# A change to a kernel

A Trainium2 kernel in raw Bass. Each change is traced through the code before it is run; then its result is given, and at the end why.

## The inputs

From the reference program:

~~~python
kernel_name = 'mk_seq_preln_d1_jaxref_r8_ea6a46'
_drawn_inputs = setup_inputs
def setup_inputs(seed: int=0):
    np.random.seed(seed)
    _w = jnp.asarray
    def _L0_attn_setup():
        import jax, jax.numpy as jnp
        import numpy as np
        NQ, NKV, HD, SW = (32, 8, 64, 64)
        QM = NQ // NKV
        def _rope_tables(L):
            inv_freq = (1.0 / 1024.0) ** jnp.linspace(0.0, 1.0, HD // 4)
            inv_freq = jnp.concatenate([inv_freq, jnp.zeros(HD // 4)])
            theta = jnp.arange(L, dtype=jnp.float32)[:, None] * inv_freq[None, :]
            return (jnp.cos(theta), jnp.sin(theta))
        def _apply_rope(x, cos, sin):
            x1, x2 = jnp.split(x, 2, axis=-1)
            return jnp.concatenate([x1 * cos + x2 * sin, -x1 * sin + x2 * cos], axis=-1)
        key = jax.random.key(seed)
        k1, k2, k3 = jax.random.split(key, 3)
        B, L, D = (1, 256, 256)
        x = jax.random.normal(k1, (B, L, D), jnp.float32)
        W_qkv = jax.random.normal(k2, (D, (NQ + 2 * NKV) * HD), jnp.float32) * 0.02
        W_out = jax.random.normal(k3, (NQ * HD, D), jnp.float32) * 0.02
        s = jnp.zeros((1, NKV, QM), jnp.float32)
        return {'x': x, 'W_qkv': W_qkv, 'W_out': W_out, 's': s}
    _L0_attn_in = _L0_attn_setup()
    def _L0_ffn_setup():
        import math
        import jax, jax.numpy as jnp
        import numpy as np
        NUM_EXPERTS = 8
        TOP_K = 2
        CAP_FACTOR = 1.25
        D_MODEL = 256
        D_HIDDEN = 1024
        B, S = (4, 256)
        key = jax.random.key(seed)
        ks = jax.random.split(key, 6)
        x = jax.random.normal(ks[0], (B, S, D_MODEL), dtype=jnp.float32)
        gating_w = jax.random.normal(ks[1], (D_MODEL, NUM_EXPERTS), dtype=jnp.float32) * (1.0 / math.sqrt(D_MODEL))
        w1 = jax.random.normal(ks[2], (NUM_EXPERTS, D_MODEL, D_HIDDEN), dtype=jnp.float32) * (1.0 / math.sqrt(D_MODEL))
        b1 = jnp.zeros((NUM_EXPERTS, D_HIDDEN), dtype=jnp.float32)
        w2 = jax.random.normal(ks[3], (NUM_EXPERTS, D_HIDDEN, D_MODEL), dtype=jnp.float32) * (1.0 / math.sqrt(D_HIDDEN))
        b2 = jnp.zeros((NUM_EXPERTS, D_MODEL), dtype=jnp.float32)
        return {'x': x, 'gating_w': gating_w, 'w1': w1, 'b1': b1, 'w2': w2, 'b2': b2}
    _L0_ffn_in = _L0_ffn_setup()
    _d = {'L0_attn_x': _L0_attn_in['x'], 'L0_attn_W_qkv': _L0_attn_in['W_qkv'], 'L0_attn_W_out': _L0_attn_in['W_out'], 'L0_attn_s': _L0_attn_in['s'], 'L0_ffn_gating_w': _L0_ffn_in['gating_w'], 'L0_ffn_w1': _L0_ffn_in['w1'], 'L0_ffn_b1': _L0_ffn_in['b1'], 'L0_ffn_w2': _L0_ffn_in['w2'], 'L0_ffn_b2': _L0_ffn_in['b2']}
    _x0 = _d['L0_attn_x']
    _d['L0_attn_x'] = jax.random.normal(jax.random.fold_in(jax.random.key(seed), 1), (4, 512, 256), dtype=_x0.dtype)
    del _x0
    return _d
def setup_inputs(seed=0):
    import zlib
    import numpy as np
    out = dict(_drawn_inputs(seed))
    spreads = {'L0_attn_s': (0.0, 0.1), 'L0_ffn_b1': (0.0, 0.1), 'L0_ffn_b2': (0.0, 0.1)}
    factors = {}
    for name, (base, spread) in spreads.items():
        noise = np.random.default_rng([zlib.crc32(name.encode()), seed]).standard_normal(out[name].shape)
        drawn = base * np.exp(spread * noise) if base else spread * noise
        out[name] = jnp.asarray(drawn.astype(out[name].dtype))
    for name, factor in factors.items():
        out[name] = (out[name] * factor).astype(out[name].dtype)
    return out
~~~

## The kernel

This version passes the check below. Parts that the changes do not touch are left out, as marked.

~~~python
from contextlib import ExitStack
import concourse.bass as bass
from concourse import mybir
from concourse.alu_op_type import AluOpType as ALU
F32 = mybir.dt.float32
F32R = mybir.dt.float32r
U32 = mybir.dt.uint32
ACT = mybir.ActivationFunctionType
AX = mybir.AxisListType.X
P = 128
B, L, D = 4, 512, 256
T = B * L
TILES = T // P
TPB = L // P
KC = D // P
NKV, QM, HD = 8, 4, 64
NQ = NKV * QM
GROUPS = B * NKV
BAND = 64
GW = QM * HD + 2 * HD
RH = HD // 4
PAIRS = QM // 2
UNITS = QM * TPB
E, HID, CAP, TOPK = 8, 1024, 640, 2
HC = HID // P
SLOTT = CAP // P
HALF = CAP // 2
# ... lines 28 to 30 left out
NOWHERE = 1.0e6
ROW = D + 1 + E
RING = 6
BLK = 32
# ... lines 35 to 37 left out
CHUNKS = 3
def moe_layer(nc, x, w_qkv, w_out, sink, gate_w, w1, b1, w2, b2, rope, out):
    ctx = ExitStack()
    with ctx:
# ... lines 42 to 44 left out
        def sem(name):
            return ctx.enter_context(nc.semaphore(name))
        def sb(name, shape, dt=F32, c=ctx):
            return c.enter_context(nc.sbuf_tensor(name, shape, dt))
        banks = [ctx.enter_context(nc.psum_tensor(f"bank{i}", [P, 512], F32)) for i in range(8)]
        FFN2 = banks[3:8]
        PV, SCORE, PROJ = banks[0:4], banks[4:7], banks[7]
# ... lines 52 to 59 left out
        x_sb = sb("x_sb", [P, TILES, D])
# ... lines 61 to 71 left out
        gate_sb = sb("gate_sb", [P, KC, BLK])
        xn2 = sb("xn2", [P, TPB, ROW])
        x2T = sb("x2T", [P, TPB * KC, P])
        before_r = sb("before_r", [P, P], F32R)
        ones_r = sb("ones_r", [P, P], F32R)
        iota8 = sb("iota8", [P, E], U32)
        norm_bias = sb("norm_bias", [P, TPB])
        gate_cols = sb("gate_cols", [P, E])
        mean_part = sb("mean_part", [P, TPB, E])
        logits = sb("logits", [P, TPB, E])
        gates = sb("gates", [P, TPB, E])
        gate_sum = sb("gate_sum", [P, TPB])
        top_val = sb("top_val", [P, TPB, 8])
        top_idx = sb("top_idx", [P, TPB, 8], U32)
        top_sum = sb("top_sum", [P, TPB])
        top_exp = sb("top_exp", [P, TPB, TOPK])
        neg_top = sb("neg_top", [P, TPB])
        onehot = sb("onehot", [P, TPB, TOPK, E])
        chosen = sb("chosen", [P, TPB, E], F32R)
        slot_base = sb("slot_base", [P, E])
        batch_total = sb("batch_total", [P, E])
        prefix = sb("prefix", [P, TPB, E])
        picked = sb("picked", [P, TPB, TOPK, E])
        slot_end = sb("slot_end", [P, TPB, TOPK])
        slot_f = sb("slot_f", [P, TPB, TOPK])
# ... lines 97 to 102 stand in the diff
        s_w_lo = sem("s_w_lo")
        s_v_out = sem("s_v_out")
        s_v_in = [sem(f"s_v_in{i}") for i in range(2)]
        s_recip_out = sem("s_recip_out")
        s_recip_in = sem("s_recip_in")
        s_wo_in = [sem(f"s_wo_in{i}") for i in range(2)]
        s_sink_in = sem("s_sink_in")
        s_small_in = sem("s_small_in")
        s_gate_in = sem("s_gate_in")
        s_b1_in = sem("s_b1_in")
        s_b2_in = sem("s_b2_in")
        s_old_in = sem("s_old_in")
        s_slot_numbers = sem("s_slot_numbers")
        s_select = sem("s_select")
        s_last_hi = sem("s_last_hi")
        s_last_lo = sem("s_last_lo")
        s_pool = sem("s_pool")
        s_pool2 = sem("s_pool2")
        s_ln = sem("s_ln")
# ... lines 122 to 211 left out
        w_raw = [sb(f"w_raw{i}", [P, KC, GW], c=actx) for i in range(2)]
        w_hi = [sb(f"w_hi{i}", [P, KC, GW], F32R, c=actx) for i in range(2)]
        w_lo = [sb(f"w_lo{i}", [P, KC, GW], F32R, c=actx) for i in range(2)]
        xcur = [sb(f"xcur{i}", [P, 2, KC, L], F32R, c=actx) for i in range(2)]
        chunk_sb = [sb(f"chunk_sb{i}", [P, L], c=actx) for i in range(CHUNKS)]
        swap_sb = [sb(f"swap_sb{i}", [P, L], c=actx) for i in range(CHUNKS)]
        rope_sb = sb("rope_sb", [P, 2, L], c=actx)
        qk_st = [sb("qk_st0", [P, PAIRS + 1, L], c=actx)]
        wo_sb = sb("wo_sb", [P, NKV * 2, D], c=actx)
        MASK_W = 2 * L - P
        mask = sb("mask", [P, MASK_W], c=actx)
        sink_neg = sb("sink_neg", [P, NQ], c=actx)
        y_sb = [sb(f"y_sb{i}", [P, 2, D], c=actx) for i in range(2)]
        v_next = sb("v_next", [P, TPB, HD], c=actx)
        qk_st.append(sb("qk_st1", [P, PAIRS + 1, L], c=actx))
# ... lines 227 to 239 left out
        ones, before = recip_wide[:, 0, 0:P], heads_sb[:, 0, 0:P]
# ... lines 241 to 245 left out
        w1_hi = sb("w1_hi", [P, KC, HID], F32R, c=mctx)
        sb("behind_w1_hi", [P, 512], c=mctx)
        w1_raw = sb("w1_raw", [P, KC, HID], c=mctx)
        w1_lo = sb("w1_lo", [P, KC, HID], F32R, c=mctx)
# ... lines 250 to 256 left out
        slots_hi = sb("slots_hi", [P, KC * CAP], F32R, c=mctx)
        slots_lo = sb("slots_lo", [P, KC * CAP], F32R, c=mctx)
# ... lines 259 to 280 left out
        x_rows = x.rearrange("b (t p) d -> p (b t) d", p=P)
# ... lines 282 to 289 left out
        PV_AT, at = {}, 0
        for n, blocks in [(20, 5), (22, 5), (24, 6)]:
            PV_AT[n] = range(at, at + blocks)
            at += blocks
# ... lines 294 to 302 left out
        def all_periods(eng, step, route, ahead):
            for g in range(GROUPS + 1):
                done = g // NKV - 1
                for n in range(UNITS):
# ... lines 307 to 314 left out
                    if 0 <= done < B - 1:
                        route((g % NKV) * UNITS + n, done, False)
# ... lines 317 to 373 left out
        def slot_bank(e, c):
            return SCORE[c] if e == 0 else banks[c]
        def chunk_cols(c):
            return slice(QM * HD, GW) if c == KV else slice((c - Q01) * P, (c - Q01) * P + P)
        block = ctx.enter_context(nc.Block())
        @block.sync
        def _(sp):
            for t in range(TPB):
                sp.dma_start(x_sb[:, t, :], x_rows[:, t, :]).then_inc(s_tile_in[t], 16)
            QW, KW = NQ * HD, NKV * HD
            w_rows = w_qkv.rearrange("(c p) n -> p c n", p=P)
            def load_w(g, j):
                if later(g - 1):
                    sp.wait_ge(s_w_lo, g - 1)
                k = g % NKV
                sp.dma_start(w_raw[j][:, :, 0:QM * HD],
                             w_rows[:, :, bass.ds(k * (QM * HD), QM * HD)]).then_inc(s_w_in[j], 16)
                sp.dma_start(w_raw[j][:, :, QM * HD:QM * HD + HD],
                             w_rows[:, :, bass.ds(k * HD + QW, HD)]).then_inc(s_w_in[j], 16)
                sp.dma_start(w_raw[j][:, :, QM * HD + HD:GW],
                             w_rows[:, :, bass.ds(k * HD + (QW + KW), HD)]).then_inc(s_w_in[j], 16)
            def swap_halves(g, c):
                q = g * CHUNKS + c
                sp.wait_ge(s_chunk_out, q + 1)
                for base in (0,) if c == KV else (0, HD):
                    for to, of in ((0, HD // 2), (HD // 2, 0)):
                        sp.dma_start(swap_sb[c][base + to:base + to + RH, :],
                                     chunk_sb[c][base + of:base + of + RH, :]).then_inc(s_swapped[c], 16)
            def k_twice(g, j):
                sp.wait_ge(s_rot, g * CHUNKS + 1)
                sp.dma_start(qk_st[j][HD:P, PAIRS, :], qk_st[j][0:HD, PAIRS, :]).then_inc(s_k_twice, 16)
# ... lines 405 to 407 left out
                    sp.wait_ge(s_v_in[(g - 1) % 2], ((g - 1) // 2 + 1) * (16 * QUADS))
                sp.dma_start(v_rows, v_next[:, :, :].rearrange("p t d -> p (t d)")).then_inc(s_v_out, 16)
            def v_in(g, j):
                sp.wait_ge(s_v_out, g * 16 + 16)
                if later(g - 1):
                    sp.wait_ge(s_pv, g - 1 + 1)
                for a in range(QUADS):
                    sp.dma_start(v_quads[j][a * BLK:(a + 1) * BLK, :, :],
                                 v_rows.rearrange("(c j) n -> j c n", j=BLK)).then_inc(s_v_in[j], 16)
            def recip_out(g):
                sp.wait_ge(s_recip, g + 1)
                if g > 0:
                    sp.wait_ge(s_recip_in, g * 32)
                sp.dma_start(recip_rows, recip_t[:, :]).then_inc(s_recip_out, 16)
            def recip_spread(g):
                sp.wait_ge(s_recip_out, g * 16 + 16)
                if later(2 * g):
                    sp.wait_ge(s_heads, 2 * g + 1)
                for p in range(PAIRS):
# ... lines 427 to 433 stand in the diff
            sp.wait_ge(s_const, 2)
            sp.dma_start(gate_sb[:, :, 0:E], gate_w.rearrange("(c p) e -> p c e", p=P)).then_inc(s_gate_in, 16)
            load_w(1, 1)
            swap_halves(0, Q23)
# ... lines 438 to 443 stand in the diff
                             x_sb[:, b * TPB:(b + 1) * TPB, :]).then_inc(s_out_init, 16)
            for g in range(GROUPS - 1):
                if g > 0:
                    recip_out(g - 1)
                    recip_spread(g - 1)
                swap_halves(g + 1, KV)
                swap_halves(g + 1, Q01)
                k_twice(g + 1, (g + 1) % 2)
                if g + 3 < GROUPS:
                    load_w(g + 3, (g + 3) % 2)
                v_out(g + 1)
                v_in(g + 1, (g + 1) % 2)
                swap_halves(g + 1, Q23)
                if g % NKV == 1 and g > NKV:
                    out_init(g // NKV - 1)
            def slot_rows_of(e):
                return slot_rows[e * CAP:(e + 1) * CAP, :].rearrange("(p j) d -> p j d", j=SLOTT)
            def slots_in(e):
                if e > 1:
# ... lines 463 to 482 left out
                         b2.rearrange("(a e) d -> a (e d)", a=1).partition_broadcast(P)
                         .rearrange("p a n -> p (a n)")).then_inc(s_b2_in, 16)
            weights_in(1)
            sp.wait_ge(s_scattered, 16 * TILES * TOPK)
            slots_in(1)
            sp.wait_ge(s_slots_turned, 3)
            slots_in(0)
            for e in range(2, E):
                slots_in(e)
                weights_in(e)
            sp.wait_ge(s_added, E * SLOTT * 16)
        @block.gpsimd
        def _(pool):
            steps = [0]
            def own(ins):
                steps[0] += 1
                ins.then_inc(s_pool, 1)
                pool.wait_ge(s_pool, steps[0])
# ... lines 501 to 511 stand in the diff
                    pool.wait_ge(s_proj, (g - 1) * CHUNKS)
                if g > 1:
                    nc.gpsimd.tensor_copy(w_hi[j][:, :, :], w_raw[j][:, :, :]).then_inc(s_w_hi, 1)
                pool.wait_ge(s_w_hi, g + 1)
                if g == 0:
                    pool.wait_ge(s_norm, TPB)
                    for c in (KV, Q01, Q23):
                        nc.gpsimd.tensor_tensor(w_lo[j][:, :, chunk_cols(c)], w_raw[j][:, :, chunk_cols(c)],
                                                w_hi[j][:, :, chunk_cols(c)].bitcast(F32),
                                                ALU.subtract).then_inc(s_w_lo if c == Q23 else s_w_first, 1)
# ... lines 522 to 528 stand in the diff
                                   channel_multiplier=1, allow_small_or_imprecise_dtypes=True))
            pool.sem_inc(s_ahead, 1)
            nc.gpsimd.memset(ones[:, :], 1.0).then_inc(s_pool2, 1)
            nc.gpsimd.iota(iota8[:, :], pattern=[[1, E]], base=0, channel_multiplier=0)
            nc.gpsimd.iota(slot_base[:, :], pattern=[[CAP, E]], base=0, channel_multiplier=0,
                           allow_small_or_imprecise_dtypes=True)
            nc.gpsimd.memset(before[:, :], 1.0).then_inc(s_pool2, 1)
            pool.wait_ge(s_pool2, 2)
            nc.gpsimd.affine_select(out=before[:, :], in_=before[:, :], compare_op=ALU.is_gt, fill=0.0, base=0,
                                    pattern=[[1, P]], channel_multiplier=-1).then_inc(s_pool2, 1)
            nc.gpsimd.tensor_copy(ones_r[:, :], ones[:, :])
            pool.wait_ge(s_pool2, 3)
            nc.gpsimd.tensor_copy(before_r[:, :], before[:, :]).then_inc(s_const, 1)
            split(0, 0, 0)
            before_group = steps[0]
            ROT_STEPS = 2
            def rotate(g, j, c):
                q = g * CHUNKS + c
                rows = slice(0, HD) if c == KV else slice(0, P)
                pool.wait_ge(s_chunk_out, q + 1)
                pool.wait_ge(s_swapped[c], g * 32 if c == KV else g * 64 if c == Q01 else (g + 1) * 64)
                if c == KV and g > 1:
                    pool.wait_ge(s_scores, (g - 1) * UNITS)
                straight, swapped = chunk_sb[c][rows, :], swap_sb[c][rows, :]
                base = before_group + (q - Q23) * ROT_STEPS
                nc.gpsimd.tensor_tensor(straight, straight, rope_sb[rows, 0, :], ALU.mult).then_inc(s_pool, 1)
                nc.gpsimd.tensor_tensor(swapped, swapped, rope_sb[rows, 1, :], ALU.mult).then_inc(s_pool, 1)
                pool.wait_ge(s_pool, base + 2)
                if q == Q23:
                    pool.wait_ge(s_rot, Q23)
                nc.gpsimd.tensor_tensor(qk_st[j][rows, PAIRS if c == KV else c - Q01, :], straight, swapped,
                                        ALU.add).then_inc(s_rot, 1)
            pool.wait_ge(s_small_in, 16)
            def pool_step(n, g, j):
# ... lines 563 to 567 left out
                if n == SINK_AT:
                    pool.wait_ge(s_neg_max, g * UNITS + UNITS)
                    nc.gpsimd.tensor_tensor(
                        sink_arg[:, :].rearrange("p (c t h) -> p c t h", c=PAIRS, h=2),
                        neg_max[j][:, :].rearrange("p (c t h) -> p c t h", c=PAIRS, h=2),
                        sink_neg[:, (g % NKV) * QM:(g % NKV + 1) * QM].rearrange("p (c h) -> p c h", h=2).unsqueeze(2)
                        .broadcast_to([P, PAIRS, TPB, 2]), ALU.subtract).then_inc(s_sink_arg, 1)
# ... lines 575 to 580 left out
                if n == RESIDUAL_AT and g < GROUPS - 1:
                    for i, odd in enumerate(ODD_ORDER):
# ... lines 583 to 585 left out
                        t = (g // NKV) * TPB + odd
                        nc.gpsimd.tensor_tensor(x_sb[:, t:t + 3:2, :], x_sb[:, t:t + 3:2, :], y_sb[odd][:, :, :],
# ... lines 588 to 602 left out
            def pool_route(r, b, last):
# ... lines 604 to 613 left out
                if r == IDS_AT:
                    if b > 0:
                        pool.wait_ge(s_scattered, b * (16 * TPB * TOPK))
                    nc.gpsimd.iota(xn2[:, :, D:D + 1].bitcast(U32), pattern=[[P, TPB], [0, 1]], base=b * L,
                                   channel_multiplier=1).then_inc(s_ids, 1)
                for c in SCATTER_AT.get(r, ()):
                    if not last:
                        pool.wait_ge(s_recip_in, ((b + 1) * NKV + r // UNITS) * 32)
# ... lines 622 to 653 left out
            def add_rows(e):
# ... lines 655 to 657 left out
                for s in range(SLOTT):
                    pool.wait_ge(s_expert_sb, e * SLOTT + s + 1)
                    nc.gpsimd.indirect_dma_start(
                        out_tokens, bass.IndirectOffsetOnAxis(ap=slots[e % 2][:, s, D:D + 1].bitcast(U32), axis=0),
# ... lines 662 to 666 left out
        def _(act):
# ... lines 668 to 672 left out
            def norm_hi(n):
                act.wait_ge(s_norm_turned, n + 1)
                if n // TPB > 1:
                    act.wait_ge(s_proj, (n // TPB - 1) * NKV * CHUNKS)
                nc.scalar.activation(xT_part(n, 0), norm_bank(n)[:, 0:D].rearrange("p (c q) -> p c q", c=KC),
# ... lines 678 to 707 left out
                        act.wait_ge(s_residual, 2 * g - 1)
                    nc.scalar.activation(y_sb[1][:, 1, :], PV[3][:, 0:D], ACT.Copy).then_inc(s_y_first_out, 1)
                if n == Y_OUT_AT and g < GROUPS - 1:
                    act.wait_ge(s_y, 2 * g + 2 + 1)
                    nc.scalar.activation(y_sb[1][:, 0, :], PV[1][:, 0:D], ACT.Copy).then_inc(s_y_out, 1)
                    if later(g):
                        act.wait_ge(s_residual, 2 * g)
                    for second in range(2):
                        ins = nc.scalar.activation(y_sb[0][:, second, :], PV[2 * second][:, 0:D], ACT.Copy)
                    ins.then_inc(s_y_out, 1)
                if n == SINK_AT:
                    act.wait_ge(s_sink_arg, g + 1)
                    if later(g):
                        act.wait_ge(s_denom, g)
                    nc.scalar.activation(sink_exp[:, :], sink_arg[:, :], ACT.Exp).then_inc(s_sink_exp, 1)
            def w_high(j):
                act.wait_ge(s_w_in[j], 48)
                nc.scalar.activation(w_hi[j][:, :, :], w_raw[j][:, :, :], ACT.Copy).then_inc(s_w_hi, 1)
            def spread(rows):
# ... lines 727 to 732 stand in the diff
            w_high(0)
            act.wait_ge(s_const, 2)
            nc.scalar.activation(sink_exp[:, 0:1], identity[:, 0:1], ACT.Exp)
            for n in range(TPB):
                norm_hi(n)
            w_high(1)
            act.wait_ge(s_proj, KV + 1)
            nc.scalar.activation(spread(chunk_sb[KV][HD:P, :]), taken(PV[3][HD:P, :]), ACT.Copy).then_inc(s_chunk_out, 1)
            act.wait_ge(s_proj, Q01 + 1)
            for h in (0, HD):
                for to, of in ((h, h + HD // 2), (h + HD // 2, h)):
                    ins = nc.scalar.activation(spread(swap_sb[Q01][to:to + HD // 2, :]), taken(PROJ[of:of + HD // 2, :]),
                                               ACT.Copy)
            ins.then_inc(s_chunk_out, 1)
            chunk_out(0, Q23)
            v_copy(0)
            def load_x(b):
                act.dma_start(x_sb[:, b * TPB:(b + 1) * TPB, :],
                             x_rows[:, b * TPB:(b + 1) * TPB, :]).then_inc(s_x_in[b], 16)
            def load_wo(k):
                for p in range(PAIRS):
                    act.dma_start(wo_sb[p * HD:(p + 1) * HD, 2 * k:2 * k + 2, :],
                                 w_out.rearrange("(k m d) n -> d k m n", m=QM, d=HD)[:, k, 2 * p:2 * p + 2, :]
                                 ).then_inc(s_wo_in[k % 2], 16)
            def zero_rows(e):
# ... lines 758 to 764 stand in the diff
                    if e == 0:
                        act.wait_ge(s_proj, GROUPS * CHUNKS)
                    if e > 0:
                        act.wait_ge(s_hidden, e * HC)
                ins = nc.scalar.activation(w1_hi[:, kc, :], w1_raw[:, kc, :], ACT.Copy)
                if kc == KC - 1:
                    ins.then_inc(s_w1_hi, 1)
            def w2_split(e, half):
                if half == 0:
                    act.wait_ge(s_w2_in, e * 16 + 32)
                    if e == 0:
                        act.wait_ge(s_rot, GROUPS * CHUNKS)
                    if e > 1:
                        act.wait_ge(s_expert, (e - 1) * SLOTT)
                rows = slice(half * (HC // 2), (half + 1) * (HC // 2))
                ins = nc.scalar.activation(w2_hi[e % 2][:, rows, :], w2_raw[:, rows, :], ACT.Copy)
                if half == 1:
                    ins.then_inc(s_w2_hi, 1)
            def act_ahead(m):
                if m in W1_IN_AT:
                    kc = W1_IN_AT[m]
                    act.wait_ge(s_proj, (B - 1) * NKV * CHUNKS)
                    act.dma_start(w1_raw[:, kc, :], w1[0, kc * P:(kc + 1) * P, :]).then_inc(s_w1_in, 16)
                if m in W2_IN_AT:
                    rows = slice(W2_IN_AT[m] * (HC // 2), (W2_IN_AT[m] + 1) * (HC // 2))
                    act.wait_ge(s_w_lo, GROUPS)
                    if W2_IN_AT[m] == 1:
                        act.wait_ge(s_proj, (GROUPS - 1) * CHUNKS)
                    act.dma_start(w2_raw[:, rows, :],
                                  w2[0].rearrange("(c p) n -> p c n", p=P)[:, rows, :]).then_inc(s_w2_in, 16)
                if m == B1_AT:
                    act.wait_ge(s_b1_turned, 1)
                    nc.scalar.activation(b1_sb[:, :, :], PROJ[:, 0:E * HC].rearrange("p (e c) -> p e c", e=E),
                                         ACT.Copy).then_inc(s_b1, 1)
                if m in W1_HI_AT:
                    w1_split(0, W1_HI_AT[m])
                if m in W2_HI_AT:
# ... lines 802 to 808 stand in the diff
                    zero_rows(m // UNITS - 2)
                if m in LATE_STD_AT:
                    root(1 + LATE_STD_AT[m], LATE_PARTS[LATE_STD_AT[m]])
                if m in LATE_NORM_AT:
                    i = LATE_NORM_AT[m]
                    act.wait_ge(s_late, 1 if i < TPB else 2)
                    act.wait_ge(s_v_out, (LATE_PERIODS[i] + 1) * 16)
                    nc.scalar.activation(xn1, x_sb[:, TPB + i, :], ACT.Identity,
                                         bias=bias_late[:, i:i + 1], scale=rstd_late[:, i:i + 1]).then_inc(s_norm, 1)
                if m in LATE_HI_AT:
                    norm_hi(TPB + LATE_HI_AT[m])
            X2T_LAST = max(X2T_AT)
            def norm2(b, t):
                if t == 0:
                    act.wait_ge(s_rstd, b + 1)
                    if later(b):
                        act.wait_ge(s_scattered, b * (16 * TPB * TOPK))
                nc.scalar.activation(xn2[:, t, 0:D], x_sb[:, b * TPB + t, :], ACT.Identity,
                                     bias=norm_bias[:, t:t + 1], scale=rstd[:, t:t + 1]).then_inc(s_norm2, 1)
            def high_row(b, t):
                nc.scalar.activation(last_hi[:, t, :], x_sb[:, b * TPB + t, :], ACT.Identity,
                                     bias=norm_bias[:, t:t + 1], scale=rstd[:, t:t + 1]).then_inc(s_last_hi, 1)
            def act_route(r, b, last):
                if r == (X2T_LAST + 1 if last else STD_AT):
                    act.wait_ge(s_logits_t, b + 1)
                    nc.scalar.activation(x2T[:, 0, :], logits_bank(last)[:, 0:P], ACT.Copy).then_inc(s_logits_out, 1)
# ... lines 835 to 839 left out
                if r in X2T_AT:
# ... lines 841 to 843 left out
                    nc.scalar.activation(x2T[:, half * 4:half * 4 + 4, :],
# ... lines 845 to 866 left out
            def slots_split(e):
                for c in range(3):
                    act.wait_ge(s_slots_turned, e * 3 + (c + 1))
                    n0, n1 = c * 512, min(KC * CAP, c * 512 + 512)
# ... lines 871 to 904 left out
        def _(dve):
# ... lines 906 to 923 left out
            def layernorm(n, first, tiles):
                for t in range(tiles):
                    dve.wait_ge(s_tile_in[t], 16)
                    ln(nc.vector.bn_stats(stats[:, t, :], x_sb[:, first + t, :]))
# ... lines 928 to 930 left out
            def normalise(n, t):
                nc.vector.tensor_scalar(xn2[:, n % TPB, 0:D], x_sb[:, n, :], mean_var[:, t, 0:1],
                                        rstd[:, t:t + 1], ALU.subtract, ALU.mult).then_inc(s_norm, 1)
            def norm_lo(n):
                dve.wait_ge(s_xT_hi, n + 1)
                nc.vector.tensor_tensor(xT_part(n, 1), norm_bank(n)[:, 0:D].rearrange("p (c q) -> p c q", c=KC),
                                        xT_part(n, 0).bitcast(F32), ALU.subtract).then_inc(s_xT_lo, 1)
            def dve_step(n, g, j):
                if 0 <= n < UNITS:
# ... lines 940 to 942 left out
                    nc.vector.tensor_tensor_reduce(
                        probs[(g * UNITS + n) % RING][:, :], SCORE[SCORE_OF[n // 2][n % 2]][:, :], mask[:, L - P - t * P:2 * L - P - t * P], -SCALE,
                        sink_neg[:, (g % NKV) * QM + h:(g % NKV) * QM + h + 1], ALU.add, ALU.min, neg_max[j][:, n:n + 1]).then_inc(s_neg_max, 1)
# ... lines 946 to 956 left out
                if n == RECIP_AT:
# ... lines 958 to 960 left out
                    nc.vector.reciprocal(recip[:, 0:UNITS].rearrange("p (c h t) -> p c t h", c=PAIRS, h=2),
                                         denom[:, :].rearrange("p (c t h) -> p c t h", c=PAIRS, h=2)
# ... lines 963 to 965 left out
                if n == HEADS_AT:
# ... lines 967 to 970 left out
                    for a in range(QUADS):
                        ins = nc.vector.tensor_tensor(
                            heads_sb[:, a, :].rearrange("p (h t i) -> p h t i", h=2, i=BLK),
                            PV[a][:, 0:2 * P].rearrange("p (h t i) -> p h t i", h=2, i=BLK),
                            recip_wide[:, a, :].rearrange("p (h t i) -> p h t i", h=2, i=BLK), ALU.mult)
                        if a % 2 == 1:
                            ins.then_inc(s_heads, 1)
                if n in LAST_RESIDUAL_AT and g == GROUPS - 1:
                    half = LAST_RESIDUAL_AT[n]
                    t = (B - 1) * TPB + 2 * half
                    dve.wait_ge(s_y, 2 * g + half + 1 + 1)
                    dve.wait_ge(s_residual, 2 * g + half)
                    nc.vector.tensor_tensor(x_sb[:, t:t + 2, :], x_sb[:, t:t + 2, :],
                                            PV[half][:, :].rearrange("p (t d) -> p t d", t=2),
                                            ALU.add).then_inc(s_residual, 1)
                    if half == 1:
                        dve.wait_ge(s_norm2, (B - 1) * TPB)
                        for a in range(TPB):
                            if a % 2 == 0:
                                dve.wait_ge(s_residual, 2 * g + a // 2 + 1)
                            ln(nc.vector.bn_stats(stats[:, a, :], x_sb[:, (B - 1) * TPB + a, :]))
# ... lines 992 to 997 stand in the diff
            for n in range(TPB):
                norm_lo(n)
            dve.wait_ge(s_ahead, 1)
            nc.vector.tensor_scalar(mask_ge[:, :], mask[:, :], 0.0, MASKED, ALU.is_ge, ALU.mult).then_inc(s_mask, 1)
            def spread(rows):
                return rows.rearrange("p (c a i) -> p a c i", a=QUADS, i=BLK)
            def times_cos(c, rows):
                return nc.vector.tensor_tensor(spread(chunk_sb[c][rows, :]),
                                               chunk_bank(c)[rows, :].rearrange("p (a c i) -> p a c i", a=QUADS, i=BLK),
                                               spread(rope_sb[rows, 0, :]), ALU.mult).then_inc(s_turn, 1)
            def rotate_k():
                rows = slice(0, HD)
                dve.wait_ge(s_proj, KV + 1)
                dve.wait_ge(s_const, 2)
                for to, of in ((0, HD // 2), (HD // 2, 0)):
                    nc.vector.tensor_tensor(spread(swap_sb[KV][to:to + HD // 2, :]),
                                            PV[3][of:of + HD // 2, :].rearrange("p (a c i) -> p a c i", a=QUADS, i=BLK),
                                            spread(rope_sb[of:of + HD // 2, 1, :]), ALU.mult).then_inc(s_turn, 1)
                times_cos(KV, rows)
                dve.wait_ge(s_turn, 3)
                nc.vector.tensor_tensor(qk_st[0][HD:P, PAIRS, :], chunk_sb[KV][rows, :], swap_sb[KV][rows, :],
                                        ALU.subtract).then_inc(s_k_twice, 16)
                nc.vector.tensor_tensor(qk_st[0][rows, PAIRS, :], chunk_sb[KV][rows, :], swap_sb[KV][rows, :],
                                        ALU.subtract).then_inc(s_rot, 1)
            def rotate_q():
                dve.wait_ge(s_chunk_out, Q01 + 1)
                times_cos(Q01, slice(0, P))
                nc.vector.tensor_tensor(swap_sb[Q01][:, :], swap_sb[Q01][:, :], rope_sb[:, 1, :], ALU.mult).then_inc(s_turn, 1)
                dve.wait_ge(s_turn, 5)
                nc.vector.tensor_tensor(qk_st[0][:, 0, :], chunk_sb[Q01][:, :], swap_sb[Q01][:, :],
# ... lines 1028 to 1031 left out
            def dve_route(r, b, last):
# ... lines 1033 to 1036 left out
                if r in STATS_AT and not last:
# ... lines 1038 to 1040 left out
                    dve.wait_ge(s_residual, b * (2 * NKV) + (2 * NKV - t % 2))
                    ln(nc.vector.bn_stats(stats[:, t, :], x_sb[:, b * TPB + t, :]))
# ... lines 1043 to 1078 left out
                if r == PLACE_AT:
# ... lines 1080 to 1082 left out
                    ins = nc.vector.tensor_tensor(prefix[:, :, :], count_bank(last)[:, 0:TPB * E].rearrange("p (t e) -> p t e", e=E),
# ... lines 1084 to 1115 left out
                if r == INDICES_AT:
# ... lines 1117 to 1121 left out
                    nc.vector.scalar_tensor_tensor(scatter_idx[:, :].rearrange("p (t c) -> p t c", c=TOPK),
                                                   full[:, :, :], NOWHERE, slot_f[:, :, :],
# ... lines 1124 to 1143 left out
            dve.wait_ge(s_const, 3)
            def dve_ahead(m):
# ... lines 1146 to 1150 left out
                if m in LATE_STATS_AT:
                    i = LATE_STATS_AT[m]
                    dve.wait_ge(s_x_in[1 + i // TPB], 16)
                    ln(nc.vector.bn_stats(stats[:, i, :], x_sb[:, TPB + i, :]))
# ... lines 1155 to 1160 left out
            def slots_split(e):
                for c in range(3):
                    n0, n1 = c * 512, min(KC * CAP, c * 512 + 512)
# ... lines 1164 to 1209 left out
        def _(pe):
            start_ahead(pe, "pe")
            pe.wait_ge(s_const, 2)
            def turn_norm(n):
                pe.wait_ge(s_norm, n + 1)
                for kc in range(KC):
# ... lines 1216 to 1223 left out
            def project(g, j, c):
# ... lines 1225 to 1230 left out
                for kc in range(KC):
                    for m, (part, w) in enumerate([(0, w_hi[j]), (1, w_hi[j]), (0, w_lo[j])]):
                        ins = nc.tensor.matmul(chunk_bank(c, g)[:, :], w[:, kc, chunk_cols(c)], xcur[g // NKV % 2][:, part, kc, :],
                                               start=(kc == 0 and m == 0), stop=(kc == KC - 1 and m == 2))
                ins.then_inc(s_proj, 1)
            def project_pair(g, j, second):
                if second:
                    pe.wait_ge(s_proj_part, g * 2)
                else:
                    pe.wait_ge(s_w_lo, g + 1)
                    pe.wait_ge(s_xT_lo, (g // NKV + 1) * TPB)
# ... lines 1242 to 1244 left out
                for kc in range(KC):
                    for m, (part, w) in enumerate([(0, w_hi[j]), (1, w_hi[j]), (0, w_lo[j])]):
                        for p in range(2):
                            c, rows = (KV, Q01)[(p + second) % 2], slice(p * HD, (p + 1) * HD)
                            ins = nc.tensor.matmul(chunk_bank(c)[:, :], w[rows, kc, chunk_cols(c)],
                                                   xcur[g // NKV % 2][rows, part, kc, :],
                                                   start=(second == 0 and kc == 0 and m == 0),
                                                   stop=(second == 1 and kc == KC - 1 and m == 2))
                            if kc == KC - 1 and m == 2:
                                ins.then_inc((s_proj_part, s_proj)[second], 1)
            def turn_v(g):
                pe.wait_ge(s_chunk_out, g * CHUNKS + (Q01 if g > 0 else KV) + 1)
                if g % NKV == 3 and g > NKV:
                    pe.wait_ge(s_x2T, 2 * (g // NKV))
                if g % NKV == 4 and g > NKV:
                    pe.wait_ge(s_centred, g // NKV)
                if g % NKV == 5 and g > NKV:
                    pe.wait_ge(s_place, g // NKV)
# ... lines 1263 to 1269 left out
            def keep_warm(count, bank, with_rows):
                for _ in range(count):
                    nc.tensor.matmul(bank[:, :], identity[:, :], with_rows, start=True, stop=True)
# ... lines 1273 to 1275 left out
            def old_rows(bank):
                nc.tensor.matmul(slot_bank(0, bank)[:, :], ones_r[:, :], before_r[:, 0:1].broadcast_to([P, 512]),
                                 start=True, stop=False)
                for m in range(bank * 4, min(bank * 4 + 4, KC * SLOTT)):
# ... lines 1280 to 1282 left out
            def pe_step(n, g, j):
                if 0 <= n < UNITS and n % 2 == 0:
# ... lines 1285 to 1293 left out
                    for hh in range(2):
                        half = slice(hh * HD, (hh + 1) * HD)
                        nc.tensor.matmul(SCORE[SCORE_OF[n // 2][hh]][:, :], qk_st[j][half, h // 2, t * P:(t + 1) * P],
                                         qk_st[j][half, PAIRS, :], start=True, stop=True).then_inc(s_scores, 1)
                if n in PV_AT:
# ... lines 1299 to 1314 left out
                    for blk in PV_AT[n]:
                        c, d = divmod(blk, TPB)
                        for a in range(QUADS):
                            rows = slice(a * BLK, (a + 1) * BLK)
                            for p in range(PAIRS):
# ... lines 1320 to 1325 left out
                if g == 0 and n in WARM_AT:
                    pe.wait_ge(s_v_next, 1)
                    keep_warm(1, PV[0], x_sb[:, 0:2, :])
# ... lines 1329 to 1332 left out
                if n in Y_AT:
                    half = Y_AT[n]
                    pe.wait_ge(s_heads, 2 * g + (half if g == GROUPS - 1 else 1) + 1 + 1)
                    if g < NKV and half == 0:
                        pe.wait_ge(s_wo_in[g % 2], (g // 2 + 1) * (16 * PAIRS))
                    if g == GROUPS - 1:
                        for a in (2 * half, 2 * half + 1):
                            for h in range(2):
                                ins = nc.tensor.matmul(
                                    PV[half][:, (a % 2) * D:(a % 2 + 1) * D], heads_sb[:, a, h * P:(h + 1) * P],
                                    wo_sb[:, (g % NKV) * 2 + h, :], start=(h == 0), stop=(h == 1))
                        ins.then_inc(s_y, 1)
                    else:
                        if half == 1:
                            pe.wait_ge(s_y_part, 2 * g + 2)
                        for second in (half, 1 - half):
                            for h in range(2):
                                for p in range(PAIRS):
                                    a, rows = 2 * second + (p + half) % 2, slice(p * HD, (p + 1) * HD)
                                    ins = nc.tensor.matmul(
                                        PV[a][:, 0:D], heads_sb[rows, a, h * P:(h + 1) * P],
                                        wo_sb[rows, (g % NKV) * 2 + h, :],
                                        start=(half == 0 and h == 0), stop=(half == 1 and h == 1))
                                    if h == 1 and half == 0 and second == 1:
                                        ins.then_inc(s_y_part, 1)
                                    if h == 1 and half == 1:
                                        ins.then_inc((s_y, s_y_high)[second], 1)
                if n == TURN_V_AT:
                    turn_v(g)
            keep_warm(3, SCORE[0], swap_sb[0][:, :])
            for n in range(TPB):
                turn_norm(n)
            for c in (KV, Q01, Q23):
                project(0, 0, c)
            pe.wait_ge(s_gate_in, 16)
            pe.wait_ge(s_const, 3)
            pe.wait_ge(s_xT_lo, TPB)
            for kc in range(KC):
# ... lines 1371 to 1376 stand in the diff
                return nc.tensor.matmul(slot_cols(kc, s0, s1), (last_hi, last_lo)[part][:, t, kc * P:(kc + 1) * P],
                                        select[:, t, s0 * P:s1 * P], start=False, stop=stop)
            def pe_route(r, b, last):
                if r == SELECT_AT and last:
                    for t, part in ((0, 0), (1, 0), (0, 1), (2, 0), (1, 1), (3, 0)):
                        if part == 0:
                            pe.wait_ge(s_select, t + 1)
                            pe.wait_ge(s_last_hi, t + 1)
                        else:
                            pe.wait_ge(s_last_lo, t + 1)
                        for i in range(len(SLOT_PIECES)):
                            last_rows(t, part, i)
                    for i in range(len(SLOT_PIECES)):
                        for t in (2, 3):
                            pe.wait_ge(s_last_lo, t + 1)
                            ins = last_rows(t, 1, i, t == 3 and i != 1)
                        if i != 1:
                            ins.then_inc(s_slots_turned, 1)
                if r in TURN_X_AT:
# ... lines 1396 to 1398 left out
                    else:
                        pe.wait_ge(s_chunk_out, (b * NKV + NKV + 3) * CHUNKS + Q01 + 1)
                    if half == 1 and not last:
                        pe.wait_ge(s_x2T, 2 * b + 1)
                    pe.wait_ge(s_residual, b * (2 * NKV) + (2 * NKV - 1 + half if last else 2 * NKV))
                    for t in (2 * half, 2 * half + 1):
                        for kc in range(KC):
                            m = t % 2 * KC + kc
                            ins = nc.tensor.transpose(turned_bank(half, last)[:, m * P:(m + 1) * P],
                                                      x_sb[:, b * TPB + t, kc * P:(kc + 1) * P], identity[:, :])
                    ins.then_inc(s_x_turned, 1)
                if r == LOGITS_AT:
                    if last:
                        pe.wait_ge(s_heads, 2 * GROUPS + 1)
                    else:
                        pe.wait_ge(s_chunk_out, (b * NKV + NKV + 4) * CHUNKS + Q01 + 1)
                    pe.wait_ge(s_x2T, b * 2 + 2)
                    for kc in range(KC):
                        for t in range(TPB):
                            ins = nc.tensor.matmul(logits_bank(last)[t * BLK:(t + 1) * BLK, 0:P], gate_sb[:, kc, :],
                                                   x2T[:, t * KC + kc, :], start=(kc == 0), stop=(kc == KC - 1))
                    ins.then_inc(s_logits_t, 1)
                if r == TURN_LOGITS_AT:
                    pe.wait_ge(s_logits_out, b + 1)
                    nc.tensor.transpose(logits_bank(last)[:, P:2 * P], x2T[:, 0, :], identity[:, :]).then_inc(s_logits, 1)
                    if last:
                        pe.wait_ge(s_b1, 1)
                        keep_warm(2, PROJ, x_sb[:, 0:2, :])
                if r == COUNT_AT:
# ... lines 1428 to 1430 left out
                    else:
                        pe.wait_ge(s_chunk_out, (b * NKV + NKV + 5) * CHUNKS + Q01 + 1)
# ... lines 1433 to 1443 left out
                    if last:
                        keep_warm(1, PROJ, x_sb[:, 0:2, :])
            all_periods(pe, pe_step, pe_route, pe_ahead)
            def turn_slots(e):
# ... lines 1448 to 1450 left out
                for m in range(KC * SLOTT):
# ... lines 1452 to 1454 left out
                    if m % 4 == 3 or m == KC * SLOTT - 1:
                        ins.then_inc(s_slots_turned, 1)
            W1X = [(w1_hi, slots_hi), (w1_hi, slots_lo), (w1_lo, slots_hi)]
            def to_hidden(e):
# ... lines 1459 to 1461 left out
                for c in range(HC):
# ... lines 1463 to 1467 left out
                    for half in range(2):
                        for kc in range(KC):
                            if n == 0:
                                pe.wait_ge(s_slots_lo, half + kc + 1)
                            for m, (w, a) in enumerate(W1X):
                                at = kc * CAP + half * HALF
                                ins = nc.tensor.matmul(banks[4 + 2 * (c % 2) + half][:, 0:HALF],
                                                       w[:, kc, c * P:(c + 1) * P], a[:, at:at + HALF],
                                                       start=(kc == 0 and m == 0), stop=(kc == KC - 1 and m == 2))
# ... lines 1477 to 1492 left out
            keep_warm(2, PROJ, x_sb[:, 0:2, :])
# ... lines 1494 to 1527 left out
~~~

## The check

Each version is built for the chip and then run in the instruction-level simulator with its race detector on. The run must end, and the outputs must be finite and agree with the reference within bounds. A version can fail by a data race, a semaphore race, a deadlock, NaN or inf, wrong values, a read of memory that it has not written, or a refusal by the build. The simulator fills memory that was never written with NaN and refuses most reads of bytes that still belong to an earlier tile. The race detector takes semaphore waits and drains, with what follows from them, as order. Queue order serves between TensorE's matmuls and transposes, except in the row-tile case below; on another engine it does not order a compute instruction's write after an earlier compute instruction's read, whatever the distance. It also counts as data races, when nothing orders them, two engines on one PSUM bank and 32-partition quadrant, reads included; two matmuls from different row tiles of one tiling mode into one bank and quadrant; and two Pool instructions in which different Q7 cores both read or both write the same 16 partitions, the cores being counted from each operand's start partition. A wait on an engine's compute instruction covers its earlier compute instructions. Most reads of SBUF or PSUM bytes last written under another tensor's name are refused, padding included.

## Change 1, to the kernel above

~~~diff
--- before.py
+++ after.py
@@ -97,6 +97,7 @@
         full = sb("full", [P, TPB, TOPK])
         scatter_idx = sb("scatter_idx", [P, TPB * TOPK], U32)
         s_const = sem("s_const")
+        s_empty_row = sem("s_empty_row")
         s_x_in = [None] + [sem(f"s_x_in{b}") for b in range(1, B)]
         s_w_in = [sem(f"s_w_in{i}") for i in range(2)]
         s_w_hi = sem("s_w_hi")
@@ -427,7 +428,6 @@
                     sp.dma_start(recip_wide[p * HD:(p + 1) * HD, :, :].rearrange("p a (c i) -> p a c i", i=BLK),
                                  recip_rows.rearrange("(x a c) i -> x a c i", x=1, a=QUADS)[:, :, p * 8:p * 8 + 8, :]
                                  .broadcast_to([HD, QUADS, 8, BLK])).then_inc(s_recip_in, 16)
-            load_w(0, 0)
             sp.dma_start(rope_sb[:, :, :], rope).then_inc(s_small_in, 16)
             sp.dma_start(sink_all, sink.rearrange("a k m -> a (k m)").partition_broadcast(P)
                          .rearrange("p a n -> p (a n)")).then_inc(s_sink_in, 16)
@@ -438,6 +438,11 @@
             v_out(0)
             v_in(0, 0)
             load_w(2, 0)
+            sp.dma_start(x_sb[:, TPB:2 * TPB, :], x_rows[:, TPB:2 * TPB, :]).then_inc(s_x_in[1], 16)
+            for p in range(PAIRS):
+                sp.dma_start(wo_sb[p * HD:(p + 1) * HD, 0:2, :],
+                             w_out.rearrange("(k m d) n -> d k m n", m=QM, d=HD)[:, 0, 2 * p:2 * p + 2, :]
+                             ).then_inc(s_wo_in[0], 16)
             def out_init(b):
                 sp.wait_ge(s_residual, (b + 1) * 2 * NKV)
                 sp.dma_start(out_rows[:, b * TPB:(b + 1) * TPB, :],
@@ -501,11 +506,6 @@
             own(nc.gpsimd.memset(identity[:, :], 0.0))
             nc.gpsimd.affine_select(out=identity[:, :], in_=identity[:, :], compare_op=ALU.not_equal, fill=1.0,
                                     base=0, pattern=[[-1, P]], channel_multiplier=1).then_inc(s_const, 1)
-            for buf in swap_sb:
-                nc.gpsimd.memset(buf[:, :], 0.0)
-            nc.gpsimd.memset(gate_sb[:, :, :], 0.0)
-            own(nc.gpsimd.memset(x2T[:, 0:KC + 1, :], 0.0))
-            nc.gpsimd.memset(x2T[:, KC, 0:1].bitcast(U32), int(NOWHERE)).then_inc(s_const, 1)
             def split(g, j, half):
                 pool.wait_ge(s_w_in[j], half * 48 + 48)
                 if later(g - 1):
@@ -522,7 +522,6 @@
                 else:
                     nc.gpsimd.tensor_tensor(w_lo[j][:, :, :], w_raw[j][:, :, :], w_hi[j][:, :, :].bitcast(F32),
                                             ALU.subtract).then_inc(s_w_lo, 1)
-            pool.wait_ge(s_const, 2)
             for a in range(QUADS):
                 own(nc.gpsimd.iota(mask[a * BLK:(a + 1) * BLK, :].rearrange("p (t c j) -> p t c j", c=QUADS, j=BLK),
                                    pattern=[[-BLK, 2 * TPB - 1], [-P, QUADS], [-1, BLK]], base=P * a + (TPB - 1) * BLK,
@@ -727,6 +726,9 @@
                 return rows.rearrange("p (c a i) -> p a c i", a=QUADS, i=BLK)
             def taken(rows):
                 return rows.rearrange("p (a c i) -> p a c i", a=QUADS, i=BLK)
+            first_w = w_qkv.rearrange("(c p) n -> p c n", p=P)
+            for at, of, width in ((0, 0, QM * HD), (QM * HD, NQ * HD, HD), (QM * HD + HD, (NQ + NKV) * HD, HD)):
+                act.dma_start(w_raw[0][:, :, at:at + width], first_w[:, :, of:of + width]).then_inc(s_w_in[0], 16)
             act.wait_ge(s_ln, 2 * TPB)
             act.wait_ge(s_eps, 1)
             nc.scalar.activation(std[:, 0:TPB], mean_var[:, 0:TPB, 1], ACT.Sqrt, bias=eps_col[:, 0:1]).then_inc(s_std, 1)
@@ -758,7 +760,7 @@
                 act.dma_start(slot_rows[e * CAP:(e + 1) * CAP, :].rearrange("(p j) d -> p j d", p=P),
                              x2T[:, 0:KC + 1, :].rearrange("p c d -> p (c d)")[:, 0:ROW].unsqueeze(1)
                              .broadcast_to([P, CAP // P, ROW])).then_inc(s_zero_rows, 16)
-            X_LOAD_AT = {1: 1, UNITS - 4: 2, UNITS + 4: 3}
+            X_LOAD_AT = {UNITS + 12: 2, 2 * UNITS + 12: 3}
             def w1_split(e, kc):
                 if kc == 0:
                     act.wait_ge(s_w1_in, e * 16 + 32)
@@ -802,7 +804,7 @@
                     w2_split(0, W2_HI_AT[m])
                 if m in X_LOAD_AT:
                     load_x(X_LOAD_AT[m])
-                if m < NKV * UNITS and m % UNITS == 9:
+                if UNITS < m < NKV * UNITS and m % UNITS == 9:
                     load_wo(m // UNITS)
                 if 2 * UNITS <= m < (E + 2) * UNITS and m % UNITS == 13:
                     act.wait_ge(s_const, 2)
@@ -992,6 +994,12 @@
                             ln(nc.vector.bn_aggr(mean_var[:, a, :], stats[:, a, :]))
             nc.vector.memset(eps_col[:, :], EPS).then_inc(s_eps, 1)
             nc.vector.memset(recip[:, :], 0.0)
+            for buf in swap_sb:
+                nc.vector.memset(buf[:, :], 0.0)
+            nc.vector.memset(gate_sb[:, :, :], 0.0)
+            nc.vector.memset(x2T[:, 0:KC + 1, :], 0.0).then_inc(s_empty_row, 1)
+            dve.wait_ge(s_empty_row, 1)
+            nc.vector.memset(x2T[:, KC, 0:1].bitcast(U32), int(NOWHERE)).then_inc(s_const, 1)
             layernorm(0, 0, TPB)
             for n in range(TPB):
                 normalise(n, n)
@@ -1371,6 +1379,7 @@
                 ins = nc.tensor.matmul(PV[2][:, 0:E], ones[:, :], gate_sb[:, kc, 0:E], start=(kc == 0), stop=(kc == KC - 1))
             ins.then_inc(s_gate_cols, 1)
             turn_v(0)
+            keep_warm(2, SCORE[0], x_sb[:, 0:2, :])
             SLOT_PIECES = [(0, 0, 4), (0, 4, 5), (1, 0, 3), (1, 3, 5)]
             def last_rows(t, part, i, stop=False):
                 kc, s0, s1 = SLOT_PIECES[i]
~~~

### Trace

1. The diff, in order.
 - New semaphore `s_empty_row`.
 - SP: `load_w(0, 0)` leaves the start of the queue.
 - SP: after `load_w(2, 0)`, x rows of batch 1 go into `x_sb[:, 4:8, :]` (`s_x_in[1]`), and two DMAs fill `wo_sb[:, 0:2, :]` (`s_wo_in[0]`).
 - Pool: the memsets of `swap_sb`, `gate_sb` and `x2T`, and the NOWHERE memset that raises `s_const`, are removed.
 - Pool: `pool.wait_ge(s_const, 2)` before the mask iotas is removed.
 - ACT: three DMAs into `w_raw[0]` at the start (`s_w_in[0]`).
 - ACT: `X_LOAD_AT` becomes `{28: 2, 44: 3}`, since UNITS = 4*4 = 16; `load_wo(0)` is dropped.
 - DVE: the removed memsets reappear before `layernorm`, the last raising `s_const`.
 - PE: `keep_warm(2, SCORE[0], x_sb[:, 0:2, :])` after `turn_v(0)`.

2. The weight load. `first_w` slices are columns 0 to 255, then `NQ * HD` = 2048 with width 64, then `(NQ + NKV) * HD` = 2560 with width 64. Destinations are 0, 256 and 320 of GW = 384. `load_w(0, 0)` used offsets 0, QW = 2048 and QW + KW = 2560, so the bytes agree. Three increments of 16 make 48, which `w_high(0)` and `split(0, 0, 0)` wait for. Could `load_w(2, 0)` mix its 48 into that count? It waits for `s_w_lo` to reach 1 under `later(g - 1)`, whose body is left out, as in the old order; with that wait, group 0's `w_lo` follows the full 48. The order between the two loads then stands.

3. The batch-1 x load and first `wo`. `x_sb[:, 4:8, :]` has no earlier printed writer; the first loads cover tiles 0 to 3. `dve_ahead` waits `s_x_in[1] >= 16`, and the same DMA supplies 16. For `wo_sb`, p = 0 and 1 fill partitions 0-63 and 64-127 with k = 0, two increments of 16; PE at g = 0 waits `16 * PAIRS` = 32. ACT's guard now starts at m > 16, so k = 1 is at m = 25 and k = 2 at m = 41. Could k = 2's increments meet the wait meant for k = 0? ACT's evacuation of group 0 waits for `s_y >= 3`, and PE raises that only after its `s_wo_in[0]` wait. The exact step constants are left out, but period 2 appears to lie beyond that evacuation. No fault follows from the printed lines.

4. The moved memsets, as operands. VectorE may write SBUF. `swap_sb` is [128, 512], `gate_sb` [128, 2, 32], and `x2T[:, 0:3, :]` is 384 fp32. The NOWHERE write overlaps the x2T zeroing, and `dve.wait_ge(s_empty_row, 1)` stands between them. A wait on an engine's compute instruction covers its earlier compute instructions, so DVE's `s_const` increment covers all these memsets. The writes are ordered within DVE; their consumers remain to be checked.

5. The count in `s_const`. Previously Pool alone made the printed increments: 1 at the identity `affine_select`, 2 at NOWHERE, 3 at `tensor_copy(before_r[:, :], before[:, :])`. One engine in that sequence fixed what each value meant, helped by `pool.wait_ge(s_const, 2)`. Now the increments are Pool identity, DVE NOWHERE and Pool `before_r`. Can Pool reach its second increment without DVE's? Its path must be followed.

6. Pool's path from identity to `before_r`:
 - `own(nc.gpsimd.iota(mask...))` four times, waiting only on `s_pool`, which Pool raises.
 - `pool.sem_inc(s_ahead, 1)`, an increment only.
 - `memset(ones)`, the iotas and `memset(before)`, then `pool.wait_ge(s_pool2, 2)`, whose two increments are Pool's.
 - `affine_select(before)`, then `pool.wait_ge(s_pool2, 3)`, again Pool's.
 - `tensor_copy(before_r)...then_inc(s_const, 1)`.
 Does `split(0, 0, 0)` close this? It has `pool.wait_ge(s_norm, TPB)`, and DVE raises `s_norm` only after the memsets, but the call comes after the `before_r` copy. The removed wait was the only one here on `s_const`. No wait on this path reaches DVE.

7. So `s_const` = 2 has two meanings: identity plus DVE's memsets, or identity plus `before_r` with DVE still at its memsets. The waits at 2 can be met by either:
 - SP: `sp.wait_ge(s_const, 2)` before the DMA into `gate_sb[:, :, 0:E]`.
 - PE: `pe.wait_ge(s_const, 2)` before `keep_warm(3, SCORE[0], swap_sb[0][:, :])`.
 - ACT: before reading `identity`, and before `zero_rows`, which sends `x2T` out.
 - DVE: inside `rotate_k`.
 For SP, the `gate_sb` DMA could land before DVE zeroes it, or PE could read unwritten `swap_sb`. The Trainium skill's architecture page says engines have their own instruction streams and synchronise only through semaphores, so a slow Pool is no order.

8. Likely timing, to rank the faults. DVE's memsets are 3*512 + 64 + 384 elements plus `recip`; at one element per cycle at 0.96 GHz, as the VectorE page gives for `memset`, that is a few microseconds including overhead. Pool must finish the identity pair, four iotas of 7*4*32 = 896 elements, and several more operations. DVE probably increments before `before_r`, so values in a run would probably come out right. The missing order remains: an increment from another engine can satisfy the same threshold. Waits at 3 require all three printed increments and are unambiguous.

9. The PE addition. `keep_warm(2, SCORE[0], x_sb[:, 0:2, :])` writes bank 4 with a [128, 512] moving operand; `x_sb` tiles 0 and 1 were loaded at the start and read by `layernorm` before `s_norm`, which PE awaited in `turn_norm`. Whether another engine still reads bank 4 depends on `norm_bank` and `chunk_bank`, which are left out. PE did wait `s_xT_lo >= TPB`, covering the `norm_lo` reads. No printed line shows a conflict.

10. Weighing: the weight, x and wo moves show no fault in the printed counts. The ambiguous threshold 2 on `s_const` holds on every schedule and is met early, at the start of SP, PE and ACT. The data race on `gate_sb` or `swap_sb` is its consequence, and probably not the actual time order. The forecast is that a semaphore race on `s_const` is reported first, with a data race as the nearest alternative.

Verdict before the run: it fails with a semaphore race (chance of passing: 5 in 100).

### Result

The version failed with a semaphore race.

~~~text
SemaphoreRace: Pool (I-1260) increments semaphore 100:s_const from 2 to 3 and is not ordered after PE (I-8195)'s wait for it >= 2, which can be met by DVE (I-5239) (incremented it to 2) and also by this update: on hardware the wait may pass after either.
~~~

## Trying a fix

Steps 5 to 7 found it: Pool I-1260 is the `before_r` copy's increment, DVE I-5239 the NOWHERE memset's, PE I-8195 the wait at 2. Removing Pool's wait unordered them. Pool must pass `s_const` = 2 before its second increment; waiting there leaves the iotas free.

~~~diff
--- before.py
+++ after.py
@@ -538,4 +538,5 @@
             nc.gpsimd.tensor_copy(ones_r[:, :], ones[:, :])
             pool.wait_ge(s_pool2, 3)
+            pool.wait_ge(s_const, 2)
             nc.gpsimd.tensor_copy(before_r[:, :], before[:, :]).then_inc(s_const, 1)
             split(0, 0, 0)
~~~

Only the identity and DVE's memsets can make 2 now, and the third increment follows both, so every wait at 2 has one meaning on SP, PE, ACT and DVE. The printed memsets before DVE's increment wait for nothing from Pool, so no deadlock cycle appears. The total stays 3. The remaining risk is a hidden conflict on bank 4 from the added `keep_warm`, whose neighbouring bank uses are left out; the printed lines show none. Chance of passing: 84 in 100.

The patched version passed the check.

The run confirms the order on `s_const`; it was not run on a chip. The one added wait cures the fault and adds little order: only the `before_r` copy newly waits for DVE's memsets, since the first subtraction in `split(0, 0, 0)` behind it already waited for `s_norm`. "Pool must pass" is too strong, since a separate semaphore for DVE's memsets, awaited by their readers, would also serve. The pass reported no conflict on bank 4, whose neighbouring uses are left out.

## Why change 1 failed

The deciding rule comes from the race detector: an increment that a wait did not count is safe when ordered after the wait or after the increments that it counted. Before the change, Pool made all three printed increments itself, with `pool.wait_ge(s_const, 2)` between the second and the third.

A chip could be harmed (not run): if Pool came first, SP's DMA into `gate_sb` could precede DVE's memset, which would then erase the gate weights.

The trace in hindsight. The forecast was right. Step 6 decided it by following Pool to `before_r` without finding a wait that reaches DVE. Step 7 is too broad in its list, and step 10 in naming ACT: only the waits of SP and PE can be met without DVE's increment. DVE's wait in `rotate_k` comes after its own increment, with the `s_xT_hi` waits of `norm_lo` between, and ACT's waits follow `act.wait_ge(s_ln, 2 * TPB)`, which, judging by the `ln(...)` calls, DVE's `layernorm` likely raises after the memsets. Step 8's guess that DVE increments before `before_r` held in the failing run, since DVE brought the count to 2. The possible data race on `gate_sb` or `swap_sb` in step 7 came from the same gap, which the wait added in the patched version closes. Step 3 on the `wo_sb` order and step 9 on bank 4 rested partly on left-out lines; the check of the patched version reported nothing there.

To carry over. When one of several increments of a counting semaphore moves to another engine, check that each increment which a wait at an intermediate value does not count is ordered after that wait or after the increments that it counts; otherwise that wait may no longer name one set of finished work.
